# A change to a kernel

A Trainium2 kernel in raw Bass. Each change is traced through the code before it is run; then its result is given, and at the end why.

## The inputs

From the reference program:

~~~python
kernel_name = 'mk_macaron_d1_jaxref_r4_7a5e9a'
_drawn_inputs = setup_inputs
def setup_inputs(seed: int=0):
    np.random.seed(seed)
    _w = jnp.asarray
    def _L0_attn_setup():
        import jax, jax.numpy as jnp
        import numpy as np
        DIM = 256
        NUM_HEADS = 16
        DIM_HEAD = DIM // NUM_HEADS
        def _softmax(logits, axis=-1):
            logits = logits - jnp.max(logits, axis=axis, keepdims=True)
            e = jnp.exp(logits)
            return e / jnp.sum(e, axis=axis, keepdims=True)
        key = jax.random.key(seed)
        kx, kq, kk, kv, ko = jax.random.split(key, 5)
        s = 1.0 / np.sqrt(DIM)
        return {'x': jax.random.normal(kx, (4, 512, DIM), dtype=jnp.float32), 'Wq': jax.random.uniform(kq, (DIM, DIM), jnp.float32, -s, s), 'Wk': jax.random.uniform(kk, (DIM, DIM), jnp.float32, -s, s), 'Wv': jax.random.uniform(kv, (DIM, DIM), jnp.float32, -s, s), 'Wo': jax.random.uniform(ko, (DIM, DIM), jnp.float32, -s, s)}
    _L0_attn_in = _L0_attn_setup()
    def _L0_ffn_setup():
        import jax, jax.numpy as jnp
        import numpy as np
        BLOCK = 16
        _GRID = jnp.array([0.0, 0.5, 1.0, 1.5, 2.0, 3.0, 4.0, 6.0], dtype=jnp.float32)
        _MID = jnp.array([0.25, 0.75, 1.25, 1.75, 2.5, 3.5, 5.0], dtype=jnp.float32)
        def fp4_quant_dequant(x):
            shape = x.shape
            xb = x.reshape(shape[:-1] + (shape[-1] // BLOCK, BLOCK))
            scale = jnp.max(jnp.abs(xb), axis=-1, keepdims=True) / 6.0
            scale = jnp.maximum(scale, jnp.float32(1e-12))
            xn = xb / scale
            idx = jnp.searchsorted(_MID, jnp.abs(xn))
            q = _GRID[idx] * jnp.sign(xn) * scale
            return q.reshape(shape)
        def fp4_linear(x, w):
            xq = fp4_quant_dequant(x)
            wq = fp4_quant_dequant(w)
            return jnp.einsum('bsk,nk->bsn', xq, wq)
        key = jax.random.key(seed)
        k1, k2, k3, k4 = jax.random.split(key, 4)
        H, I = (256, 704)
        x = jax.random.normal(k1, (4, 1024, H), dtype=jnp.float32)
        w_gate = jax.random.normal(k2, (I, H), dtype=jnp.float32) * 0.02
        w_up = jax.random.normal(k3, (I, H), dtype=jnp.float32) * 0.02
        w_down = jax.random.normal(k4, (H, I), dtype=jnp.float32) * 0.02
        return {'x': x, 'w_gate': w_gate, 'w_up': w_up, 'w_down': w_down}
    _L0_ffn_in = _L0_ffn_setup()
    _d = {'L0_attn_x': _L0_attn_in['x'], 'L0_attn_Wq': _L0_attn_in['Wq'], 'L0_attn_Wk': _L0_attn_in['Wk'], 'L0_attn_Wv': _L0_attn_in['Wv'], 'L0_attn_Wo': _L0_attn_in['Wo'], 'L0_ffn_w_gate': _L0_ffn_in['w_gate'], 'L0_ffn_w_up': _L0_ffn_in['w_up'], 'L0_ffn_w_down': _L0_ffn_in['w_down']}
    _x0 = _d['L0_attn_x']
    _d['L0_attn_x'] = jax.random.normal(jax.random.fold_in(jax.random.key(seed), 1), (8, 1024, 256), dtype=_x0.dtype)
    del _x0
    return _d
def setup_inputs(seed=0):
    import zlib
    import numpy as np
    out = dict(_drawn_inputs(seed))
    spreads = {}
    factors = {'L0_attn_Wq': 5.036, 'L0_attn_Wk': 4.892}
    for name, (base, spread) in spreads.items():
        noise = np.random.default_rng([zlib.crc32(name.encode()), seed]).standard_normal(out[name].shape)
        drawn = base * np.exp(spread * noise) if base else spread * noise
        out[name] = jnp.asarray(drawn.astype(out[name].dtype))
    for name, factor in factors.items():
        out[name] = (out[name] * factor).astype(out[name].dtype)
    return out
~~~

## The kernel

This version passes the check below. Parts that the changes do not touch are left out, as marked.

~~~python
import numpy as np
import concourse.bass as bass
from concourse import mybir
from contextlib import ExitStack
F32 = mybir.dt.float32
BF16 = mybir.dt.bfloat16
F32R = mybir.dt.float32r
U32 = mybir.dt.uint32
ALU = mybir.AluOpType
ACT = mybir.ActivationFunctionType
AX = mybir.AxisListType
P = 128
BATCH, SEQ, DIM = 8, 1024, 256
HIDDEN = 704
# ... lines 15 to 18 left out
KD = DIM // P
KH = -(-HIDDEN // P)
LAST_H = HIDDEN - (KH - 1) * P
BLK = 16
NB_D, NB_H = DIM // BLK, HIDDEN // BLK
# ... lines 24 to 28 left out
MAGIC_SCALE = float(2 ** 22)
MAGIC_FLOOR = 1.5 * MAGIC_SCALE
# ... lines 31 to 42 left out
def blocks(ap):
    return ap.rearrange("p (b i) -> p b i", i=BLK)
def spread(ap, n=BLK):
    return ap.unsqueeze(2).broadcast_to([ap.shape[0], ap.shape[1], n])
def passes(a, b):
    return (a[0], b[0]), (a[0], b[1]), (a[1], b[0])
def build(nc, x_in, wq_in, wk_in, wv_in, wo_in, wg_in, wu_in, wd_in, y_out):
    V, S, G, T = nc.vector, nc.scalar, nc.gpsimd, nc.tensor
    top = ExitStack()
    with top:
        def sem(name):
            return top.enter_context(nc.semaphore(name))
        def sb(ctx, name, shape, dt):
            return ctx.enter_context(nc.sbuf_tensor(name, shape, dt))
        gu_ps = top.enter_context(nc.psum_tensor("gu_ps", [P, 3, CHUNK], F32))
        xd_ps = top.enter_context(nc.psum_tensor("xd_ps", [P, CHUNK], F32))
        hT_ps = top.enter_context(nc.psum_tensor("hT_ps", [P, 2, CHUNK], F32))
        av_ps = top.enter_context(nc.psum_tensor("av_ps", [P, 2, CHUNK], F32))
        bank = [gu_ps[:, 0, :], gu_ps[:, 1, :], gu_ps[:, 2, :], xd_ps[:, :]]
        wide = [hT_ps[:, :, :], av_ps[:, :, :]]
        xs = sb(top, "xs", [P, TILES, DIM], F32)
        def split_weight(ctx, name, shape):
            return [sb(ctx, f"{name}_{part}", shape, F32R) for part in ("hi", "lo")]
# ... lines 66 to 72 stand in the diff
        ident_bf = sb(top, "ident_bf", [P, P], BF16)
        mask_qk = sb(top, "mask_qk", [P, CHUNK], F32)
        mask_kq = sb(top, "mask_kq", [P, P], BF16)
        minus_half = sb(top, "minus_half", [P, 4], F32)
        eps_tile = sb(top, "eps_tile", [P, 4], F32)
        def group_buffers(ctx, r):
            return (sb(ctx, f"q_stack{r}", [P, GROUP, SEQ], BF16), sb(ctx, f"k_stack{r}", [P, GROUP, SEQ], BF16),
                    sb(ctx, f"v_group{r}", [P, SEQ_TILES, GROUP, VCOLS], F32))
        ring = [group_buffers(top, 0)]
        until_qkv = top.enter_context(ExitStack())
        wqkvT = split_weight(until_qkv, "wqkvT", [P, 3, KD, DIM])
        qk_parts = [nc.dram_tensor(f"{n}_parts", [3, DIM, ROWS], BF16, kind="Internal").ap() for n in "qk"]
        v_ones = nc.dram_tensor("v_ones", [TILES, P, HEADS, VCOLS], F32, kind="Internal").ap()
        max_rows = nc.dram_tensor("max_rows", [BATCH * GROUPS, 2, GROUP * SEQ], BF16, kind="Internal").ap()
        attn_rows = nc.dram_tensor("attn_rows", [ROWS, DIM], F32, kind="Internal").ap()
# ... lines 88 to 90 left out
        with ExitStack() as ctx:
            raw = [sb(ctx, "raw_gate", [P, KH, DIM], F32), sb(ctx, "raw_up", [P, KH, DIM], F32),
                   sb(ctx, "raw_down", [P, KD, KH * P], F32)]
            raw_qkvo = sb(ctx, "raw_qkvo", [P, 4, KD, DIM], F32)
            WN = KH * DIM
            amax, neg_scale, dscale, rec = (sb(ctx, f"w_{n}", [P, 3, WN // BLK], F32)
                                            for n in ("amax", "neg_scale", "dscale", "rec"))
            vv = sb(ctx, "w_v", [P, 3, WN], F32)
            mm = sb(ctx, "w_magic", [P, WN], F32)
            uu = sb(ctx, "w_u", [P, WN], F32)
            zeroed, consts, negated, w_step, w_rec, w_over, w_fp4, w_ready, w_tp, w_hi, w_rest, w_lo = (
# ... lines 102 to 128 left out
            fours = [turns[i:i + 4] for i in range(0, len(turns), 4)]
            def place(q, slot, cols, rows):
                return bank[q % W_BANKS][0:cols, slot * P:slot * P + rows]
            with nc.Block() as block:
                @block.sync
                def _(sp):
                    sp.wait_ge(zeroed, 1)
                    for w, src in enumerate((wg_in, wu_in)):
# ... lines 137 to 139 left out
                        sp.dma_start(raw[w][0:LAST_H, KH - 1, :], src[full:HIDDEN, :]).then_inc(w_loaded[w], 16)
                    down = wd_in.rearrange("(o p) n -> p o n", p=P)
                    sp.dma_start(raw[2][:, :, 0:HIDDEN], down).then_inc(w_loaded[2], 16)
                    sp.dma_start(raw[2][:, :, HIDDEN:KH * P], down[:, :, (KH - 1) * P:HIDDEN]).then_inc(w_loaded[2], 16)
# ... lines 144 to 150 left out
                def _(pool):
                    G.memset(ident[:], 0.0).then_inc(consts, 1)
                    G.memset(mask_qk[:], 0.0).then_inc(consts, 1)
                    G.memset(mask_kq[:], 0.0).then_inc(consts, 1)
                    G.memset(minus_half[:], -0.5).then_inc(consts, 1)
                    G.memset(eps_tile[:], EPS).then_inc(consts, 1)
                    pool.wait_ge(consts, 5)
                    G.affine_select(out=ident[:], in_=ident[:], compare_op=ALU.not_equal, fill=1.0, base=0,
                                    pattern=[[-1, P]], channel_multiplier=1).then_inc(consts, 1)
                    G.affine_select(out=mask_qk[:], in_=mask_qk[:], compare_op=ALU.is_ge, fill=MASKED, base=CHUNK - P,
                                    pattern=[[-1, CHUNK]], channel_multiplier=1).then_inc(consts, 1)
                    G.affine_select(out=mask_kq[:], in_=mask_kq[:], compare_op=ALU.is_ge, fill=MASKED, base=0,
                                    pattern=[[1, P]], channel_multiplier=-1).then_inc(consts, 1)
                    pool.wait_ge(consts, 6)
                    G.tensor_copy(ident_bf[:], ident[:]).then_inc(consts, 1)
                    def over_scale(w):
                        n = sizes[w]
                        pool.wait_ge(w_rec, w + 1)
                        G.tensor_tensor(blocks(vv[:, w, :n]), blocks(flat_raw[w]), spread(rec[:, w, :n // BLK]),
                                        ALU.mult).then_inc(w_over, 1)
                    def times_scale(w):
                        n = sizes[w]
                        pool.wait_ge(w_fp4, w + 1)
                        G.tensor_tensor(blocks(flat_raw[w]), blocks(vv[:, w, :n]), spread(neg_scale[:, w, :n // BLK]),
                                        ALU.mult).then_inc(w_ready, 1)
                    over_scale(0)
                    over_scale(1)
                    times_scale(0)
                    over_scale(2)
                    times_scale(1)
                    times_scale(2)
                @block.vector
                def _(dve):
                    V.memset(raw[0][:, KH - 1, :], 0.0)
                    V.memset(raw[1][:, KH - 1, :], 0.0).then_inc(zeroed, 1)
                    dve.wait_ge(consts, 6)
                    V.tensor_scalar(neg_ident[:], ident[:], -1.0, None, ALU.mult).then_inc(negated, 1)
                    steps = 0
                    def scale(w):
                        nonlocal steps
                        nb = sizes[w] // BLK
                        dve.wait_ge(w_loaded[w], 32)
                        V.tensor_reduce(amax[:, w, :nb], blocks(flat_raw[w]), AX.X, ALU.max,
                                        apply_absolute_value=True).then_inc(w_step, 1)
                        dve.wait_ge(w_step, steps + 1)
                        V.tensor_scalar(dscale[:, w, :nb], amax[:, w, :nb], TIE_DOWN / 6.0, SCALE_MIN * TIE_DOWN,
                                        ALU.mult, ALU.max).then_inc(w_step, 1)
                        V.tensor_scalar(neg_scale[:, w, :nb], amax[:, w, :nb], -1.0 / 6.0, -SCALE_MIN, ALU.mult,
                                        ALU.min).then_inc(w_step, 1)
                        dve.wait_ge(w_step, steps + 3)
                        V.reciprocal(rec[:, w, :nb], dscale[:, w, :nb]).then_inc(w_rec, 1)
                        steps += 3
                    def fp4(w):
# ... lines 204 to 206 left out
                        V.tensor_scalar(m.bitcast(U32), v.bitcast(U32), EXPONENT_BITS, HALF_MANTISSA,
                                        ALU.bitwise_and, ALU.bitwise_or).then_inc(w_step, 1)
                        dve.wait_ge(w_step, steps + 1)
                        V.tensor_scalar(m, m, 1.5, MAGIC_SCALE, ALU.max, ALU.mult).then_inc(w_step, 1)
                        dve.wait_ge(w_step, steps + 2)
                        V.tensor_tensor(u, m, v, ALU.add).then_inc(w_step, 1)
                        dve.wait_ge(w_step, steps + 3)
                        V.tensor_tensor(v, m, u, ALU.subtract).then_inc(w_fp4, 1)
# ... lines 215 to 223 left out
                def _(pe):
                    pe.wait_ge(consts, 9)
                    def transposes(q):
# ... lines 227 to 231 left out
                        if q >= W_BANKS:
                            pe.wait_ge(w_lo, q - W_BANKS + 1)
                        for slot, (_, src, _, cols, rows, _) in enumerate(fours[q]):
                            last = T.matmul(place(q, slot, cols, rows), src, ident[0:rows, 0:rows], is_transpose=True,
                                            start=slot == 0, stop=True, skip_group_check=True)
                        last.then_inc(w_tp, 1)
                    def less_high(q):
                        pe.wait_ge(w_hi, q + 1)
                        for slot, (_, _, dst, cols, rows, _) in enumerate(fours[q]):
                            last = T.matmul(place(q, slot, cols, rows), neg_ident[0:cols, 0:cols], dst[0], start=False,
                                            stop=True, skip_group_check=True)
                        last.then_inc(w_rest, 1)
                    pe.wait_ge(negated, 1)
                    for q in range(len(fours)):
# ... lines 246 to 248 left out
                    less_high(len(fours) - 1)
                @block.scalar
                def _(act):
                    def copy(q, part, ready, copied):
                        act.wait_ge(ready, q + 1)
                        for slot, (_, _, dst, cols, rows, low) in enumerate(fours[q]):
                            last = S.copy(dst[part], place(q, slot, cols, rows)[low if part else slice(0, cols), :])
                        last.then_inc(copied, 1)
                    for q in range(len(fours)):
                        copy(q, 0, w_tp, w_hi)
                        if q:
                            copy(q - 1, 1, w_rest, w_lo)
                    copy(len(fours) - 1, 1, w_rest, w_lo)
        out_sem = {n: sem(f"out_{n}") for n in "aT aT_hi aT_lo proj resid".split()}
        A_RING = 4
        a_loaded = [sem(f"a_loaded{i}") for i in range(A_RING)]
        def output_projection(ctx):
            s = out_sem
            CT = CHUNK // P
            CHUNKS = ROWS // CHUNK
            attn_in = sb(ctx, "out_a", [P, A_RING, CT, DIM], F32)
            aT = [sb(ctx, f"out_aT_{part}", [P, 2, KD, CHUNK], F32R) for part in ("hi", "lo")]
            aT_ps = wide
            proj_ps = (bank[0:2], bank[2:4])
            def done(eng, name, c):
                if isinstance(c, int) and c < 0:
                    return
                eng.wait_ge(s[name], c + 1)
# ... lines 277 to 297 left out
            def tensor(pe, part):
# ... lines 299 to 319 left out
                if part == 2:
                    done(pe, "resid", CHUNKS - 1)
            def scalar(act, part):
                def step(c, r, turn):
                    if has(c + 1):
# ... lines 325 to 327 left out
                        for k in range(KD):
                            last = S.copy(aT[0][:, buf, k, :], aT_ps[buf][:, k, :])
                        last.then_inc(s["aT_hi"], 1)
                chunks(act, step, part)
            def vector(dve, part):
                def step(c, r, turn):
                    if has(c + 1):
                        buf = (r + 1) % 2
                        done(dve, "aT_hi", c + 1)
                        for k in range(KD):
                            last = V.tensor_tensor(aT[1][:, buf, k, :], aT_ps[buf][:, k, :],
                                                   aT[0][:, buf, k, :].bitcast(F32), ALU.subtract)
                        last.then_inc(s["aT_lo"], 1)
                    if has(c):
                        done(dve, "proj", c)
                        for u in range(2):
                            rows = xs[:, bass.ds(c * CT + 2 * u, 2), :].rearrange("p t c -> p (t c)")
                            last = V.tensor_tensor(rows, proj_ps[r % 2][u][:, :], rows, ALU.add)
                        last.then_inc(s["resid"], 1)
                chunks(dve, step, part)
# ... lines 348 to 354 stand in the diff
            s = ffn_sem
            AHEAD, BEHIND = 6, 3
            BOTH = ("dscale", "nscale", "rec")
            with ExitStack() as ctx:
                begin = begin(ctx) if begin else {}
                end = end or {}
                def tmp(name, shape, dt=F32):
                    return sb(ctx, f"ffn{phase}_{name}", shape, dt)
                NB = NB_H + NB_D
                OF_H, OF_Z = slice(0, NB_H), slice(NB_H, NB)
                stats, aggr, eps_var, rstd, shift = (tmp("stats", [P, 6]), tmp("aggr", [P, 2]), tmp("eps_var", [P, 1]),
                                                     tmp("rstd", [P, 1]), tmp("shift", [P, 1]))
                u_z, g_z, xq = (tmp(n, [P, DIM]) for n in ("u_z", "g_z", "xq"))
                z, v_z = (tmp(n, [P, 2, DIM]) for n in ("z", "v_z"))
                silu, h, u_h, g_h = (tmp(n, [P, HIDDEN]) for n in ("silu", "h", "u_h", "g_h"))
                hq = tmp("hq", [P, KH * P])
                v_h = tmp("v_h", [P, 2, HIDDEN])
                amax, dscale, rec = (tmp(n, [P, NB]) for n in ("amax", "dscale", "rec"))
                nscale = tmp("nscale", [P, 2, NB])
                xT = [tmp(f"xT_{part}", [P, 2, KD * P], F32R) for part in ("hi", "lo")]
                hT = [tmp(f"hT_{part}", [P, KH * P], F32R) for part in ("hi", "lo")]
                gu_flat = gu_ps[:, :, :].rearrange("p a c -> p (a c)")
                gate_ps, up_ps = gu_flat[:, 0:HIDDEN], gu_flat[:, HIDDEN:2 * HIDDEN]
                av_flat = av_ps[:, :, :].rearrange("p a c -> p (a c)")
# ... lines 379 to 385 stand in the diff
                def ok(i):
                    return not isinstance(i, int) or 0 <= i < TILES
                def done(eng, name, i):
                    before = (base + 1) if name not in BOTH else phase * (TILES + 4) + 5
                    if isinstance(i, int):
                        i = min(i, TILES - 1)
                        if i + before <= 0:
                            return
                    eng.wait_ge(s[name], i + before)
# ... lines 395 to 407 left out
                    for i in range(last, TILES + BEHIND):
                        step(i, i % 2)
                        if name in end and i in (TILES - 2, TILES):
                            if name == "tensor" and i == TILES:
                                done(eng, "h", TILES - 1)
                            c = -2 if i < TILES else -1
                            end[name](eng, c, c % 2, c // 2)
                with nc.Block() as block:
# ... lines 416 to 440 stand in the diff
                                                       in1=x_tile(i - 3), op0=ALU.mult,
                                                       op1=ALU.add).then_inc(s["resid"], 1)
                            if ok(i) or ok(i + 4):
                                of = slice(0 if ok(i) else NB_H, NB if ok(i + 4) else NB_H)
                                done(dve, "dscale", i)
                                done(dve, "v_h", i - 1)
# ... lines 447 to 461 stand in the diff
                                                       op0=ALU.max, op1=ALU.subtract).then_inc(s["g_h"], 1)
                            if ok(i + 3):
                                done(dve, "u_z", i + 3)
# ... lines 465 to 479 stand in the diff
                                    dve.wait_ge(x_loaded[b], 16)
                            elif (i + AHEAD) % SEQ_TILES == 0:
                                dve.wait_ge(x_loaded[(i + AHEAD) // SEQ_TILES], 16)
                        steps("vector", dve, step, other_batches if phase == 0 else None)
# ... lines 484 to 489 stand in the diff
                                done(pool, "amax_h", i)
                                done(pool, "rec", i - 1)
# ... lines 492 to 497 stand in the diff
                                G.tensor_scalar(nscale[:, par, of], amax[:, of], -1.0 / 6.0, -SCALE_MIN,
                                                ALU.mult, ALU.min).then_inc(s["nscale"], 1)
                            if ok(i):
                                done(pool, "u_h", i - 2)
# ... lines 502 to 557 stand in the diff
                                S.activation(silu[:], gate_ps, ACT.Silu).then_inc(s["silu"], 1)
                            if ok(i - 1):
                                done(act, "g_h", i - 2)
                                done(act, "g_z", i + 2)
                                done(act, "v_h", i - 1)
                                S.activation(av_h.bitcast(F32R), v_h[:, 1 - par, :], ACT.Abs,
                                             scale=MAGIC_SCALE).then_inc(s["av_h"], 1)
                            if ok(i + 3):
                                done(act, "g_h", i - 2)
                                done(act, "g_z", i + 2)
# ... lines 568 to 573 stand in the diff
                        def up_project(n, buf):
                            cols = GU_BANKS[n]
                            for k in range(KD):
                                for m, (x, w) in enumerate(passes(xT, wguT)):
                                    last = T.matmul(gu_ps[:, n, 0:cols.stop - cols.start], x[:, buf, k * P:(k + 1) * P],
                                                    w[:, k, cols], start=k == 0 and m == 0, stop=k == KD - 1 and m == 2)
                            return last
                        def step(i, par):
                            if ok(i):
                                done(pe, "xT_lo", i)
                                done(pe, "silu", i - 1)
                                up_project(0, par)
                            if ok(i + 1):
                                done(pe, "resid", i - 4)
                                done(pe, "xT_lo", i)
                                done(pe, "xq", i + 1)
                                for k in range(KD):
# ... lines 591 to 602 stand in the diff
                                up_project(2, par).then_inc(s["up"], 1)
                            if ok(i - 3):
                                done(pe, "resid", i - 4)
                                done(pe, "xT_hi", i + 1)
                                done(pe, "xT_lo", i + 1)
                                done(pe, "hT_lo", i - 3)
                                for k in range(KH - 1):
                                    for n, (x, w) in enumerate(passes(hT, wdT)):
# ... lines 611 to 618 stand in the diff
                                for k in range(KH):
                                    last = T.matmul(hT_flat[:, k * P:(k + 1) * P], hq[:, k * P:(k + 1) * P], ident[:],
                                                    is_transpose=True, start=k % 4 == 0, stop=True, skip_group_check=True)
                                last.then_inc(s["hT"], 1)
                        steps("tensor", pe, step)
                    if store:
                        @block.sync
                        def _(sp):
# ... lines 627 to 629 left out
                            with sp.Fori(0, TILES // 2) as it:
                                sp.wait_ge(s["resid"], it * 2 + (base + 2))
                                sp.dma_start(y_view[:, bass.ds(it * 2, 2), :],
                                             xs[:, bass.ds(it * 2, 2), :]).then_inc(s["stored"], 16)
                            sp.wait_ge(s["stored"], 16 * (TILES // 2))
        att_sem = {n: sem(f"att_{n}") for n in
                   ("cleared smax reduced mx mT m_hi m_lo m_stored scoresA scoresB probsA probsB diag taken causal pv "
                    "o_sb oT rl ao filled").split()}
# ... lines 638 to 641 left out
        def fill(sp, b, g):
            r = g % RING
            qs, ks, vs = ring[r]
            cols = bass.ds(b * SEQ, SEQ)
            q, k = (p[:, g * GROUP * DH:(g + 1) * GROUP * DH, cols].rearrange("a (h d) t -> a d h t", d=DH)
                    for p in qk_parts)
            at = 0
            for part, times in ((0, 3), (1, 2), (2, 1)):
                for n in range(times):
                    sp.dma_start(qs[at:at + DH, :, :], q[part]).then_inc(stack_loaded[r], 16)
                    sp.dma_start(ks[at:at + DH, :, :], k[n]).then_inc(stack_loaded[r], 16)
# ... lines 653 to 660 left out
        CT = CHUNK // P
# ... lines 662 to 664 left out
        stats = sb(until_qkv, "qkv_stats", [P, CT, 6], F32)
        aggr = sb(until_qkv, "qkv_aggr", [P, CT, 2], F32)
        eps_var = sb(until_qkv, "qkv_eps_var", [P, CT], F32)
        rstd = sb(until_qkv, "qkv_rstd", [P, CT], F32)
# ... lines 669 to 683 left out
        def qkv_vector(dve, c, par, turn):
            s = qkv_sem
            parts, rest = (out_buffers.get(n) for n in ("parts", "rest"))
            def rests(js):
                for j in js:
                    qkv_part_done(dve, "lo", c - 2, j, 4)
                    qkv_part_done(dve, "hi", c, j, 4)
                    V.tensor_tensor(rest[:, par, j, :], qk_ps[j][:, :], parts[:, par, j, 0, :],
                                    ALU.subtract).then_inc(s["rest"], 1)
            if has_chunk(c + 2):
# ... lines 694 to 696 left out
                last.then_inc(s["stats"], 1)
# ... lines 698 to 700 left out
            if has_chunk(c + 2):
                for t in range(CT):
                    last = V.bn_aggr(aggr[:, t, :], stats[:, t, :])
                last.then_inc(s["aggr"], 1)
# ... lines 705 to 721 left out
        def qkv_gpsimd(pool, c, par, turn):
            s = qkv_sem
            parts, rest = (out_buffers.get(n) for n in ("parts", "rest"))
            if has_chunk(c + 2):
                qkv_done(pool, "aggr", c + 2)
                G.tensor_tensor(eps_var[:], aggr[:, :, 1:2].rearrange("p t o -> p (t o)"),
                                eps_tile[:, :], ALU.add).then_inc(s["eps"], 1)
                qkv_done(pool, "z", c + 1)
                qkv_done(pool, "eps", c + 2)
                G.tensor_tensor(rstd[:], eps_var[:], minus_half[:, 0:CT],
                                ALU.pow).then_inc(s["rstd"], 1)
            if has_chunk(c):
                for j in range(4):
                    qkv_part_done(pool, "mid", c, j, 4)
                    G.tensor_tensor(parts[:, par, j, 2, :], rest[:, par, j, :], parts[:, par, j, 1, :],
                                    ALU.subtract).then_inc(s["lo"], 1)
# ... lines 738 to 772 left out
        def qkv_scalar(act, c, par, turn):
            s = qkv_sem
            parts, rest, vst = (out_buffers.get(n) for n in ("parts", "rest", "vst"))
            def highs(js):
                for j in js:
                    qkv_part_done(act, "qk", c, j, 4)
                    S.copy(parts[:, par, j, 0, :], qk_ps[j][:, :]).then_inc(s["hi"], 1)
# ... lines 780 to 789 left out
            if has_chunk(c):
                for j in range(2):
                    qkv_part_done(act, "rest", c, j, 4)
                    S.copy(parts[:, par, j, 1, :], rest[:, par, j, :]).then_inc(s["mid"], 1)
                highs((2, 3))
                for j in range(2, 4):
                    qkv_part_done(act, "rest", c, j, 4)
                    S.copy(parts[:, par, j, 1, :], rest[:, par, j, :]).then_inc(s["mid"], 1)
# ... lines 798 to 807 left out
        def project_qkv():
            s = qkv_sem
            with ExitStack() as ctx:
# ... lines 811 to 826 left out
                with nc.Block() as block:
                    @block.vector
                    def _(dve):
                        V.memset(vst[:, :, :, :, DH:VCOLS], 1.0).then_inc(s["ones"], 1)
# ... lines 831 to 862 left out
        def attention():
# ... lines 864 to 909 left out
            with ExitStack() as ctx:
# ... lines 911 to 945 left out
                with nc.Block() as block:
# ... lines 947 to 986 left out
                    def _(pe):
# ... lines 988 to 1019 left out
                        def turn_max(b, g, ps):
                            once(pe, "mx", b * GROUPS + g, 1)
                            T.transpose(ps[0:GROUP * SEQ_TILES, 0:P], row_max[:], ident[:]).then_inc(s["mT"], 1)
                        def score_head(b, g, i, pair, e):
# ... lines 1024 to 1032 left out
                            if t >= 4 * j and i not in DIAG:
                                mm = T.matmul(scores[pair][:, e, 0:P], ident_bf[:], mask_kq[:], start=False, stop=True,
                                              skip_group_check=True)
# ... lines 1036 to 1104 left out
                    def _(act):
                        act.wait_ge(s["cleared"], 2)
                        def m_hi(b, g, ps):
# ... lines 1108 to 1111 left out
                            S.copy(mT[:, 0, :], ps[0:GROUP * SEQ_TILES, 0:P]).then_inc(s["m_hi"], 1)
                        def copy_out(b, g, j):
# ... lines 1114 to 1116 left out
                            S.copy(o_sb[:], o_ps[:, :]).then_inc(s["o_sb"], 1)
                        m_hi(0, 0, turn_ps[first_bank_of["turn_max", 0]])
                        def group(b, g, last):
                            n = b * GROUPS + g
                            prev, nxt = before(b, g), later(b, g, 1, last)
                            for i, w in enumerate(widths):
                                diag = DIAG.index(i) if i in DIAG else None
                                for pair, (sc, pr) in enumerate(pairs):
# ... lines 1125 to 1131 left out
                                    if w > first:
                                        S.activation(probs[:, pair, i % 2, :, first:w], scores[pair][:, :, first:w],
                                                     ACT.Exp, scale=DH ** -0.5).then_inc(s[pr], 1)
                                if diag is not None:
                                    for pair in range(2):
                                        once(act, "causal", n * (2 * len(DIAG)), 2 * diag + pair + 1)
                                        S.activation(probs[:, pair, i % 2, :, 0:P], diag_scores[:, pair, diag % 2, :, :],
                                                     ACT.Exp, scale=DH ** -0.5).then_inc(s["diag"], 1)
# ... lines 1140 to 1148 left out
                    def _(pool):
                        for r in range(RING):
                            if r == 2:
                                qkv_stored(pool)
                            G.memset(ring[r][1][STACK:STACK_MAX, :, :], -1.0).then_inc(s["filled"], 1)
# ... lines 1154 to 1168 left out
                    def _(dve):
                        V.memset(part_max[:], MASKED).then_inc(s["cleared"], 1)
                        V.memset(o_ps[:, :], 0.0).then_inc(s["cleared"], 1)
# ... lines 1172 to 1190 left out
                        def finish_max(b, g):
# ... lines 1192 to 1194 left out
                            V.tensor_reduce(row_max[:], part_max[:, :, :, :].rearrange("p h t c -> p (h t) c"),
                                            AX.X, ALU.max).then_inc(s["mx"], 1)
                        def m_lo(b, g, ps):
                            n = b * GROUPS + g
                            once(dve, "m_hi", n, 1)
                            V.tensor_tensor(mT[:, 1, :], ps[0:GROUP * SEQ_TILES, 0:P], mT[:, 0, :],
                                            ALU.subtract).then_inc(s["m_lo"], 1)
# ... lines 1202 to 1209 left out
                        def divide(b, g, j):
# ... lines 1211 to 1214 left out
                            V.tensor_tensor(ao[:, j, :, :].rearrange("p t (h d) -> p t h d", h=GROUP),
                                            sums(j)[:, :, :, 0:DH],
                                            rl[:, :, :].unsqueeze(3).broadcast_to([P, 4, GROUP, DH]),
                                            ALU.mult).then_inc(s["ao"], 1)
# ... lines 1219 to 1270 left out
~~~

## The check

Each version is built for the chip and then run in the instruction-level simulator with its race detector on. The run must end, and the outputs must be finite and agree with the reference within bounds. A version can fail by a data race, a semaphore race, a deadlock, NaN or inf, wrong values, a read of memory that it has not written, or a refusal by the build. The simulator fills memory that was never written with NaN and refuses most reads of bytes that still belong to an earlier tile.

## Change 1, to the kernel above

~~~diff
--- before.py
+++ after.py
@@ -66,7 +66,7 @@
         wguT = split_weight(top, "wguT", [P, KD, 2 * HIDDEN])
         wdT = split_weight(top, "wdT", [P, KH - 1, DIM])
         assert 2 * LAST_H == P
-        wdT_last = sb(top, "wdT_last", [P, DIM], F32R)
+        wdT_last, wdT_last_hi = (sb(top, n, [P, DIM], F32R) for n in ("wdT_last", "wdT_last_hi"))
         woT = split_weight(top, "woT", [P, KD, DIM])
         ident = sb(top, "ident", [P, P], F32)
         neg_ident = sb(top, "neg_ident", [P, P], F32R)
@@ -348,7 +348,7 @@
                 done(dve, "resid", CHUNKS - 5 + 2 * part)
             return {"sync": sync, "tensor": tensor, "scalar": scalar, "vector": vector}
         names = ("stats aggr eps rstd shift z amax_z amax_h dscale nscale rec v_h v_z av_h av_z u_h u_z g_h g_z hq xq "
-                 "xT xT_hi xT_lo gate up silu h hT hT_hi hT_rest hT_lo down resid stored").split()
+                 "xT xT_hi xT_lo gate up silu h hT hT_hi hT_lo down resid stored").split()
         ffn_sem = {n: sem(f"ffn_{n}") for n in names}
         def feed_forward(phase, store, begin=None, end=None):
             base = phase * TILES
@@ -379,7 +379,6 @@
                 av_h, av_z = av_flat[:, 0:HIDDEN], av_flat[:, HIDDEN:HIDDEN + DIM]
                 hT_flat = hT_ps[:, :, :].rearrange("p a c -> p (a c)")[:, 0:KH * P]
                 xT_ps, down_ps = xd_ps[:, 0:DIM], xd_ps[:, DIM:2 * DIM]
-                HT_BANKS = [(0, slice(0, 4 * P)), (1, slice(4 * P, 6 * P))]
                 GU_BANKS = [slice(a, min(a + CHUNK, 2 * HIDDEN)) for a in range(0, 2 * HIDDEN, CHUNK)]
                 def x_tile(i):
                     return flat(xs[:, bass.ds(i, 1), :])
@@ -416,25 +415,39 @@
                     @block.vector
                     def _(dve):
                         def step(i, par):
+                            if ok(i - 3):
+                                done(dve, "hT_hi", i - 3)
+                                done(dve, "down", i - 4)
+                                V.tensor_tensor(hT[1][:], hT_flat, hT[0][:].bitcast(F32),
+                                                ALU.subtract).then_inc(s["hT_lo"], 1)
+                            if ok(i + 6):
+                                done(dve, "aggr", i + 5)
+                                V.bn_stats(stats[:], x_tile(i + 6)).then_inc(s["stats"], 1)
                             if ok(i):
                                 done(dve, "silu", i)
                                 done(dve, "up", i)
                                 done(dve, "v_h", i - 1)
                                 V.tensor_tensor(h[:], silu[:], up_ps, ALU.mult).then_inc(s["h"], 1)
-                            if ok(i + 6):
-                                done(dve, "aggr", i + 5)
-                                V.bn_stats(stats[:], x_tile(i + 6)).then_inc(s["stats"], 1)
+                            if ok(i + 4):
+                                done(dve, "z", i + 4)
+                                done(dve, "nscale", i - 1)
+                                V.tensor_reduce(amax[:, OF_Z], blocks(z[:, par, :]), AX.X, ALU.max,
+                                                apply_absolute_value=True).then_inc(s["amax_z"], 1)
                             if ok(i):
                                 done(dve, "h", i)
                                 done(dve, "nscale", i - 1)
-                            if ok(i + 6):
-                                done(dve, "stats", i + 6)
-                                done(dve, "shift", i + 5)
-                            if ok(i):
                                 V.tensor_reduce(amax[:, OF_H], blocks(h[:]), AX.X, ALU.max,
                                                 apply_absolute_value=True).then_inc(s["amax_h"], 1)
-                            if ok(i + 6):
-                                V.bn_aggr(aggr[:], stats[:]).then_inc(s["aggr"], 1)
+                            if ok(i + 3):
+                                done(dve, "av_h", i - 1)
+                                done(dve, "av_z", i + 3)
+                                V.scalar_tensor_tensor(out=u_z[:], in0=av_z, scalar=MAGIC_FLOOR, in1=v_z[:, 1 - par, :],
+                                                       op0=ALU.max, op1=ALU.add).then_inc(s["u_z"], 1)
+                            if ok(i - 1):
+                                done(dve, "av_h", i - 1)
+                                done(dve, "av_z", i + 3)
+                                V.scalar_tensor_tensor(out=u_h[:], in0=av_h, scalar=MAGIC_FLOOR, in1=v_h[:, 1 - par, :],
+                                                       op0=ALU.max, op1=ALU.add).then_inc(s["u_h"], 1)
                             if ok(i - 3):
                                 done(dve, "down", i - 3)
                                 V.scalar_tensor_tensor(out=x_tile(i - 3), in0=down_ps, scalar=0.5,
@@ -447,15 +460,6 @@
                                 done(dve, "v_z", i + 3)
                                 V.reciprocal(rec[:, of], dscale[:, of]).then_inc(s["rec"], 1)
                             if ok(i - 1):
-                                done(dve, "av_h", i - 1)
-                                done(dve, "av_z", i + 3)
-                                V.scalar_tensor_tensor(out=u_h[:], in0=av_h, scalar=MAGIC_FLOOR, in1=v_h[:, 1 - par, :],
-                                                       op0=ALU.max, op1=ALU.add).then_inc(s["u_h"], 1)
-                            if ok(i + 3):
-                                done(dve, "av_z", i + 3)
-                                V.scalar_tensor_tensor(out=u_z[:], in0=av_z, scalar=MAGIC_FLOOR, in1=v_z[:, 1 - par, :],
-                                                       op0=ALU.max, op1=ALU.add).then_inc(s["u_z"], 1)
-                            if ok(i - 1):
                                 done(dve, "u_h", i - 1)
                                 done(dve, "hq", i - 2)
                                 V.scalar_tensor_tensor(out=g_h[:], in0=av_h, scalar=MAGIC_FLOOR, in1=u_h[:],
@@ -465,15 +469,15 @@
                                 done(dve, "xq", i + 2)
                                 V.scalar_tensor_tensor(out=g_z[:], in0=av_z, scalar=MAGIC_FLOOR, in1=u_z[:],
                                                        op0=ALU.max, op1=ALU.subtract).then_inc(s["g_z"], 1)
+                            if ok(i + 6):
+                                done(dve, "stats", i + 6)
+                                done(dve, "shift", i + 5)
                             if ok(i + 2):
                                 done(dve, "xT_hi", i + 2)
                                 V.tensor_tensor(xT[1][:, par, :], xT_ps, xT[0][:, par, :].bitcast(F32),
                                                 ALU.subtract).then_inc(s["xT_lo"], 1)
-                            if ok(i + 5):
-                                done(dve, "z", i + 5)
-                                done(dve, "nscale", i)
-                                V.tensor_reduce(amax[:, OF_Z], blocks(z[:, 1 - par, :]), AX.X, ALU.max,
-                                                apply_absolute_value=True).then_inc(s["amax_z"], 1)
+                            if ok(i + 6):
+                                V.bn_aggr(aggr[:], stats[:]).then_inc(s["aggr"], 1)
                         def other_batches(i):
                             if i is None:
                                 for b in range(2, BATCH):
@@ -484,6 +488,27 @@
                     @block.gpsimd
                     def _(pool):
                         def step(i, par):
+                            if ok(i - 2):
+                                done(pool, "hT", i - 3)
+                                done(pool, "g_h", i - 2)
+                                for to, of in ((0, 0), (HIDDEN, HIDDEN - LAST_H)):
+                                    n = min(HIDDEN, KH * P - to)
+                                    last = G.tensor_tensor(blocks(hq[:, to:to + n]), blocks(g_h[:, of:of + n]),
+                                                           spread(nscale[:, par, of // BLK:(of + n) // BLK]), ALU.mult)
+                                last.then_inc(s["hq"], 1)
+                            if ok(i + 2):
+                                done(pool, "xT", i + 1)
+                                done(pool, "g_z", i + 2)
+                                G.tensor_tensor(blocks(xq[:]), blocks(g_z[:]), spread(nscale[:, par, OF_Z]),
+                                                ALU.mult).then_inc(s["xq"], 1)
+                            if ok(i + 5):
+                                done(pool, "aggr", i + 5)
+                                done(pool, "z", i + 4)
+                                G.tensor_tensor(eps_var[:], aggr[:, 1:2], eps_tile[:, 0:1],
+                                                ALU.add).then_inc(s["eps"], 1)
+                                done(pool, "eps", i + 5)
+                                G.tensor_tensor(rstd[:], eps_var[:], minus_half[:, 0:1],
+                                                ALU.pow).then_inc(s["rstd"], 1)
                             if ok(i) or ok(i + 4):
                                 of = slice(0 if ok(i) else NB_H, NB if ok(i + 4) else NB_H)
                                 done(pool, "amax_z", i + 4)
@@ -492,6 +517,17 @@
                                 pool.nop(nofuse=True)
                                 G.tensor_scalar(dscale[:, of], amax[:, of], TIE_DOWN / 6.0, SCALE_MIN * TIE_DOWN,
                                                 ALU.mult, ALU.max).then_inc(s["dscale"], 1)
+                            if ok(i + 5):
+                                done(pool, "rstd", i + 5)
+                                pool.nop(nofuse=True)
+                                G.tensor_scalar(shift[:], aggr[:, 0:1], rstd[:], -1.0, ALU.mult,
+                                                ALU.mult).then_inc(s["shift"], 1)
+                            if ok(i + 4):
+                                done(pool, "u_z", i + 2)
+                                done(pool, "rec", i)
+                                G.tensor_tensor(blocks(v_z[:, par, :]), blocks(z[:, par, :]), spread(rec[:, OF_Z]),
+                                                ALU.mult).then_inc(s["v_z"], 1)
+                            if ok(i) or ok(i + 4):
                                 done(pool, "hq", i - 2)
                                 done(pool, "xq", i + 2)
                                 pool.nop(nofuse=True)
@@ -502,56 +538,10 @@
                                 done(pool, "rec", i)
                                 G.tensor_tensor(blocks(v_h[:, par, :]), blocks(h[:]), spread(rec[:, OF_H]),
                                                 ALU.mult).then_inc(s["v_h"], 1)
-                            if ok(i - 1):
-                                done(pool, "hT", i - 2)
-                                done(pool, "g_h", i - 1)
-                                for to, of in ((0, 0), (HIDDEN, HIDDEN - LAST_H)):
-                                    n = min(HIDDEN, KH * P - to)
-                                    last = G.tensor_tensor(blocks(hq[:, to:to + n]), blocks(g_h[:, of:of + n]),
-                                                           spread(nscale[:, 1 - par, of // BLK:(of + n) // BLK]), ALU.mult)
-                                last.then_inc(s["hq"], 1)
-                            if ok(i + 4):
-                                done(pool, "u_z", i + 2)
-                                done(pool, "rec", i)
-                                G.tensor_tensor(blocks(v_z[:, par, :]), blocks(z[:, par, :]), spread(rec[:, OF_Z]),
-                                                ALU.mult).then_inc(s["v_z"], 1)
-                            if ok(i + 3):
-                                done(pool, "xT", i + 2)
-                                done(pool, "g_z", i + 3)
-                                G.tensor_tensor(blocks(xq[:]), blocks(g_z[:]), spread(nscale[:, 1 - par, OF_Z]),
-                                                ALU.mult).then_inc(s["xq"], 1)
-                            if ok(i + 6):
-                                done(pool, "aggr", i + 6)
-                                G.tensor_tensor(eps_var[:], aggr[:, 1:2], eps_tile[:, 0:1],
-                                                ALU.add).then_inc(s["eps"], 1)
-                                done(pool, "z", i + 5)
-                                done(pool, "eps", i + 6)
-                                G.tensor_tensor(rstd[:], eps_var[:], minus_half[:, 0:1],
-                                                ALU.pow).then_inc(s["rstd"], 1)
-                                done(pool, "rstd", i + 6)
-                                pool.nop(nofuse=True)
-                                G.tensor_scalar(shift[:], aggr[:, 0:1], rstd[:], -1.0, ALU.mult,
-                                                ALU.mult).then_inc(s["shift"], 1)
                         steps("gpsimd", pool, step)
                     @block.scalar
                     def _(act):
                         def step(i, par):
-                            if ok(i - 3):
-                                done(act, "down", i - 4)
-                                done(act, "hT", i - 3)
-                                S.copy(hT[0][:], hT_flat).then_inc(s["hT_hi"], 1)
-                            if ok(i + 5):
-                                done(act, "v_z", i + 3)
-                                done(act, "shift", i + 5)
-                                S.activation(z[:, 1 - par, :], x_tile(i + 5), ACT.Identity, bias=shift[:],
-                                             scale=rstd[:]).then_inc(s["z"], 1)
-                            if ok(i + 1):
-                                done(act, "up", i - 1)
-                                done(act, "xT", i + 1)
-                                S.copy(xT[0][:, 1 - par, :], xT_ps).then_inc(s["xT_hi"], 1)
-                            if ok(i - 3):
-                                done(act, "hT_rest", i - 3)
-                                S.copy(hT[1][:], hT_flat).then_inc(s["hT_lo"], 1)
                             if ok(i):
                                 done(act, "h", i - 1)
                                 done(act, "gate", i)
@@ -568,6 +558,20 @@
                                 done(act, "v_z", i + 3)
                                 S.activation(av_z.bitcast(F32R), v_z[:, 1 - par, :], ACT.Abs,
                                              scale=MAGIC_SCALE).then_inc(s["av_z"], 1)
+                            if ok(i + 5):
+                                done(act, "v_z", i + 3)
+                                done(act, "shift", i + 5)
+                                S.activation(z[:, 1 - par, :], x_tile(i + 5), ACT.Identity, bias=shift[:],
+                                             scale=rstd[:]).then_inc(s["z"], 1)
+                            if ok(i + 2):
+                                done(act, "up", i)
+                                done(act, "xT", i + 2)
+                                S.copy(xT[0][:, par, :], xT_ps).then_inc(s["xT_hi"], 1)
+                            if ok(i - 2):
+                                done(act, "down", i - 3)
+                                done(act, "hT_lo", i - 3)
+                                done(act, "hT", i - 2)
+                                S.copy(hT[0][:], hT_flat).then_inc(s["hT_hi"], 1)
                         steps("scalar", act, step)
                     @block.tensor
                     def _(pe):
@@ -591,12 +595,6 @@
                                     last = T.transpose(xT_ps[:, k * P:(k + 1) * P], xq[:, k * P:(k + 1) * P],
                                                        ident[:])
                                 last.then_inc(s["xT"], 1)
-                            if ok(i - 3):
-                                done(pe, "hT_hi", i - 3)
-                                for at, cols in HT_BANKS:
-                                    last = T.matmul(hT_flat[:, cols], neg_ident[:], hT[0][:, cols], start=False,
-                                                    stop=True, skip_group_check=True)
-                                last.then_inc(s["hT_rest"], 1)
                             if ok(i):
                                 done(pe, "h", i - 1)
                                 up_project(1, par).then_inc(s["gate"], 1)
@@ -611,8 +609,8 @@
                                         T.matmul(down_ps, x[:, k * P:(k + 1) * P], w[:, k, :],
                                                  start=k == 0 and n == 0, stop=False)
                                 T.matmul(down_ps, hT[0][:, (KH - 1) * P:KH * P], wdT_last[:, :], start=False, stop=False)
-                                T.matmul(down_ps, hT[1][0:LAST_H, (KH - 1) * P:KH * P],
-                                         wdT_last[0:LAST_H, :], start=False, stop=True).then_inc(s["down"], 1)
+                                T.matmul(down_ps, hT[1][:, (KH - 1) * P:KH * P], wdT_last_hi[:, :], start=False,
+                                         stop=True).then_inc(s["down"], 1)
                             if ok(i - 2):
                                 done(pe, "hT_lo", i - 3)
                                 done(pe, "hq", i - 2)
~~~

### Trace

1. The hunks in order.
 - Setup: `wdT_last_hi` joins `wdT_last`, both [P, DIM] F32R, 1 KiB a partition.
 - Names: semaphore `hT_rest` goes.
 - `HT_BANKS` goes.
 - Vector: `hT_lo` becomes `V.tensor_tensor(hT[1][:], hT_flat, hT[0]...)`. `bn_stats`, `amax_z`, `u_z` and `u_h` move earlier and `bn_aggr` moves to the end; `amax_z` now works on tile i+4.
 - Gpsimd: `hq` works on i-2, `xq` on i+2, and `eps`/`rstd`/`shift` on i+5; `v_z` precedes `nscale`.
 - Scalar: the copy into `hT[1]` goes, `hT_hi` works on i-2 and `xT_hi` on i+2, both at the end of the step.
 - Tensor: the negated-identity matmul goes. The last down matmul reads `hT[1][:, ...]` and `wdT_last_hi[:, :]` over 128 rows.

2. Removed waits. The old tensor block waited `hT_hi` and raised `hT_rest`; scalar waited on `hT_rest`. The vector now waits `done(dve, "hT_hi", i - 3)` and `done(dve, "down", i - 4)`, then increments `hT_lo`. No printed line still names `hT_rest`. The vector subtraction has one PSUM input, `hT_flat`, with the other in SBUF, so it stays within the Trainium skill's PSUM rule of at most one tensor input from PSUM for VectorE. Its [128, 768] shapes agree.

3. Is `hT_ps` touched by two engines at once? Scalar reads it for tile i-2 after `hT`; vector reads it after `hT_hi`; PE overwrites it after `done(pe, "hT_lo", i - 3)`. The three accesses form a chain. `hT[0]` is rewritten only after `done(act, "down", i - 3)` and `done(act, "hT_lo", i - 3)`, which covers both readers.

4. `nscale` slots. Step i writes slot par for h tile i and z tile i+4. `hq` at step i takes h tile i-2, written at step i-2, same parity; `xq` takes z tile i+2, also written at step i-2. Both read `par`, and the overwrite later in step i waits `done(pool, "hq", i - 2)` and `done(pool, "xq", i + 2)`. Slots agree.

5. `z` and `xT` slots. Scalar writes z tile i+5 into `1 - par`, so tile t sits in slot t mod 2; `amax_z` and `v_z` read tile i+4 in `par`. `xT_hi` writes tile i+2 into `par`, last read by the up-projection of tile i, and waits `done(act, "up", i)`. Correct.

6. Does the prologue start? Vector i=-6 gives stats(0) and aggr(0). Pool i=-5 waits aggr(0) and gives shift(0); scalar i=-5 gives z(0). Vector i=-4 makes amax_z(0): for `nscale` at -5 the count is -5+5=0, so no wait is issued. Pool i=-4 gives dscale, count 1; vector gives rec, count 1; pool then gives v_z(0). Scalar i=-3 gives av_z(0), vector i=-3 gives u_z(0) and g_z(0), pool i=-2 gives xq(0). Tensor i=-1 gives xT(0), which scalar i=-2 copies and vector i=-2 subtracts. No cycle appears here.

7. Middle trip i=10. Vector needs hT_hi(7), made at scalar step 9 from hT(7) at the end of tensor step 9, from hq(7) at pool step 9, from g_h(7) at vector step 8. Tensor step 10 writes xT(11) after resid(6) (vector step 9) and xq(11) (pool step 9). down(7) needs hT_lo(7), the first instruction of vector step 10, and xT_lo(11), the end of vector step 9. That vector step 9 waits on xT_hi(11), from xT(11), which is early in tensor step 10. resid(7) in vector step 10 follows down(7). Pool's dscale needs amax_h(10), which precedes resid in vector order. Every edge goes backward, so no deadlock is visible.

8. Last trips. `ok` limits each block; at i = TILES+2, `ok(i - 3)` still admits hT_lo, down and resid of the last tile, and hT_hi for it ran at i = TILES+1. `steps` runs to TILES+BEHIND with BEHIND 3, so the last index is TILES+2. Counts match.

9. `av_ps`. `av_h` spans columns 0-703 and `av_z` 704-959, sharing a bank. `u_z` and `u_h` both wait for av_h(i-1) and av_z(i+3), so neither reads beside a scalar write. The next scalar writes wait g_h and g_z of the previous step.

10. `aggr`, `rstd`, `shift`. `bn_aggr` for i+6 waits shift(i+5). rstd for i+5 is written after `done(pool, "z", i + 4)`, after z has read the old rstd and shift. Ordered.

11. Who writes `wdT_last_hi` before its first read? The diff shows its allocation and its read `wdT_last_hi[:, :]` only. The weight set-up copies go through `S.copy(dst[part], ...)`, whose `dst` entries are made in left-out lines. Those lines are not altered by this change and come from a passing version in which the name `wdT_last_hi` did not exist; they cannot name it. No memset of it is added. The new buffer also has its own allocation beside `wdT_last`, so writes to `wdT_last` do not fill it.

12. What do its bytes do? LAST_H = 704 - 5*128 = 64. `wdT_last` stacks high in rows 0-63 with, by the old slice, the high weights used alone there. The old instruction read `wdT_last[0:LAST_H, :]`, written bytes. The new one multiplies all 128 rows of the low activations by `wdT_last_hi`. Filled with NaN, it puts NaN into every `down_ps` column on down(0), then into `x_tile(0)` through resid(0). It happens at tensor step 3 of phase 0, on every schedule, and nothing gates it.

13. Space. The buffer adds 1 KiB a partition; the total cannot be formed from the printed lines.

14. Weighing. The reordered FFN schedule holds on the printed waits and slots. The certain fault is the first down matmul, which reads `wdT_last_hi`, memory that no line writes. It would show as a read of unwritten memory, and otherwise as the NaN it spreads; the cause is the former, so that is the forecast.

Verdict before the run: it reads memory that it has not written, or goes out of bounds (chance of passing: 3 in 100).

### Result

The version read memory that it had not written, or went out of bounds.

~~~text
RuntimeError: Attempt to read data for sbuf tensor wdT_last_hi (id: 12) accessed memory that's uninitialized
~~~

## Trying a fix

Step 11 found it: the message's `wdT_last_hi` (id 12) is allocated and read, never written. By step 12's layout it needs high weights in rows 0-63 and zeros in 64-127, which meet the duplicated tail. The set-up scalar block, owning `wdT_last`, can supply both.

~~~diff
--- before.py
+++ after.py
@@ -260,4 +260,8 @@
                             copy(q - 1, 1, w_rest, w_lo)
                     copy(len(fours) - 1, 1, w_rest, w_lo)
+                    act.wait_ge(w_lo, len(fours))
+                    S.copy(wdT_last_hi[0:LAST_H, :], wdT_last[0:LAST_H, :].bitcast(F32)).then_inc(w_lo, 1)
+                    S.activation(wdT_last_hi[LAST_H:P, :], wdT_last[LAST_H:P, :].bitcast(F32), ACT.Abs,
+                                 scale=0.0).then_inc(w_lo, 1)
         out_sem = {n: sem(f"out_{n}") for n in "aT aT_hi aT_lo proj resid".split()}
         A_RING = 4
~~~

All 128 rows are written before the block ends, after `w_lo` counts every copy. Zeros in rows 64-127 leave each low tail activation multiplied once by its high weight. The two extra increments follow all counted ones. The space already passed the build. Remaining risks are the likely row layout of `wdT_last` in left-out lines, and a fault of the reordered schedule, mainly where phases meet, that the early stop hid. Chance of passing: 77 in 100.

The patched version passed the check.

The run confirms that every row of `wdT_last_hi` is now written before it is read, with outputs within bounds; the patched version was not run on a chip. The patch cures the fault and keeps the whole change. The outputs agree with the row layout of `wdT_last` that the forecast left open, but the lines that set it are left out. The two extra `w_lo` increments were not tested alone. Restoring the `wdT_last[0:LAST_H, :]` read would be another mend, at the cost of the widened matmul.

## Why change 1 failed

The rule that decides the case is the check's own: a version can fail by a read of memory that it has not written, and here the last down matmul's read of `wdT_last_hi` is one. In the passing kernel the last down matmul read `wdT_last[0:LAST_H, :]`, rows that the weight set-up had filled, so no further buffer had to be prepared.

A chip would be harmed too (not run): without set-up writes, rows 0 to 63 lack the weights that the product needs, so `down_ps` takes in whatever SBUF held, and no line corrects it.

The trace in hindsight. Steps 11 and 12 decided it. "Every edge goes backward" in step 7 is loose: as that step itself says, vector step 9 waits on tensor step 10, so the edges run back in order of completion and not always in step number. Step 11 rested partly on left-out weight set-up lines, argued from the name being new; the message settles that. Step 12's row layout of `wdT_last` also leans on left-out lines; the passing copy of rows 0 to 63 agrees with it. The patched version keeps the reordered schedule unchanged and passed, so that schedule shows no fault under this check.

To carry over. When a change gives an instruction a newly allocated operand, or widens the slice that it reads, find the instruction that writes each part of what is read before the first read.
